# A change to a kernel

A Trainium2 kernel in raw Bass. Each change is traced through the code before it is run; then its result is given, and at the end why.

## The inputs

From the reference program:

~~~python
kernel_name = 'mk_rec_standalone_d1_rec_r8_ea7a4e'
_drawn_inputs = setup_inputs
def setup_inputs(seed: int=0):
    np.random.seed(seed)
    _w = jnp.asarray
    def _rec_inputs():
        import jax
        import jax.numpy as jnp
        _rk = jax.random.key(seed)
        r_input = -0.000520686 + 1.00062 * jax.random.normal(jax.random.fold_in(_rk, 1), (512, 64, 16), jnp.float32)
        return r_input
    r_input = _rec_inputs()
    def _L0_rec_setup():
        import jax, jax.numpy as jnp
        import numpy as np
        BATCH, FIELDS, EMBED = (256, 64, 16)
        LAYERS = [128, 128, 128]
        key = jax.random.key(seed)
        ks = jax.random.split(key, 7)
        inp = {'input': jax.random.normal(ks[0], (BATCH, FIELDS, EMBED), dtype=jnp.float32)}
        in_ch = [FIELDS * FIELDS, FIELDS * LAYERS[0], FIELDS * LAYERS[1]]
        for i, (cin, cout) in enumerate(zip(in_ch, LAYERS)):
            scale = 1.0 / np.sqrt(cin)
            inp[f'W{i}'] = jax.random.uniform(ks[1 + 2 * i], (cout, cin), jnp.float32, -scale, scale)
            inp[f'b{i}'] = jax.random.uniform(ks[2 + 2 * i], (cout,), jnp.float32, -scale, scale)
        return inp
    _L0_rec_all = _L0_rec_setup()
    _L0_rec_in = {k: v for k, v in _L0_rec_all.items() if k in ('W0', 'b0', 'W1', 'b1', 'W2', 'b2')}
    del _L0_rec_all
    return {'r_input': r_input, 'L0_rec_W0': _L0_rec_in['W0'], 'L0_rec_b0': _L0_rec_in['b0'], 'L0_rec_W1': _L0_rec_in['W1'], 'L0_rec_b1': _L0_rec_in['b1'], 'L0_rec_W2': _L0_rec_in['W2'], 'L0_rec_b2': _L0_rec_in['b2']}
def setup_inputs(seed=0):
    import zlib
    import numpy as np
    out = dict(_drawn_inputs(seed))
    spreads = {}
    factors = {}
    for name, (base, spread) in spreads.items():
        noise = np.random.default_rng([zlib.crc32(name.encode()), seed]).standard_normal(out[name].shape)
        drawn = base * np.exp(spread * noise) if base else spread * noise
        out[name] = jnp.asarray(drawn.astype(out[name].dtype))
    for name, factor in factors.items():
        out[name] = (out[name] * factor).astype(out[name].dtype)
    return out
~~~

## The kernel

This version passes the check below. Lines that stand in the diff are not repeated here, as marked.

~~~python
from contextlib import ExitStack
import concourse.bass as bass
from concourse import mybir
F32 = mybir.dt.float32
F32R = mybir.dt.float32r
ALU = mybir.AluOpType
ACT = mybir.ActivationFunctionType
AX = mybir.AxisListType
B, F, D = 512, 64, 16
O = 128
P = 128
L = 3
TILE_B = P // D
HALF = P // 2
HALF_B = TILE_B // 2
TILES = 4
GROUP = TILES * P
GROUP_B = TILES * TILE_B
GROUPS = B // GROUP_B
QUARTERS = 4
QG = GROUPS // QUARTERS
QB = B // QUARTERS
ZT = F // 4 + 1
ZLAST = F // 2
ZCOPIES = 3
UPPER_LOWER, LOWER_UPPER = slice(ZLAST, 2 * ZLAST), slice(2 * ZLAST, 3 * ZLAST)
ZSLOTS = 9
CF = 4
CHUNK = CF * O
CHUNKS = F // CF
YB = 4
HELPED = (1, 4, 7, 10, 13)
HN = len(HELPED)
SUMMED = tuple(c for c in range(CHUNKS) if c not in HELPED)
SN = CF * len(SUMMED)
HSLOTS = 3
POOL_STEPS = HN + 1
LAYER2_AT = 12
# ... lines 39 to 44 stand in the diff
AHEAD_AT = [9 + t * 46 // (ZT - 1) for t in range(ZT)]
LEFT_PARTS_AT = AHEAD_AT[-1] - 5
LEFT_LOWER_AT = AHEAD_AT[-1] - 4
# ... lines 48 to 57 stand in the diff
def last_in(t, slots):
    return max(range(t % slots, ZT, slots))
def cin_kernel(nc, x, w0, b0, w1, b1, w2, b2, out):
    with ExitStack() as ctx:
        def sb(name, shape, dt=F32):
            return ctx.enter_context(nc.sbuf_tensor(name, shape, dt))
        def ps(name, shape):
            return ctx.enter_context(nc.psum_tensor(name, shape, F32))
        def sem(name):
            return ctx.enter_context(nc.semaphore(name))
        w1h = sb("w1h", [P, CHUNKS, CHUNK], F32R)
        w1l = sb("w1l", [P, CHUNKS, CHUNK], F32R)
        w2t = sb("w2t", [P, F, O])
        gram = sb("gram", [P, F, QB])
        w0t = sb("w0t", [P, ZT - 1, O])
        w0left = sb("w0left", [P, O], F32R)
        z = sb("z", [P, ZSLOTS, GROUP])
        zleft = sb("zleft", [P, GROUP], F32R)
        xg = sb("xg", [P, GROUP])
        x1h = sb("x1h", [P, GROUP], F32R)
        x1l = sb("x1l", [P, GROUP], F32R)
        x0t = sb("x0t", [P, TILES, F])
        bd = sb("bd", [P, 2, GRAM + HALF_B])
        acc = sb("acc", [P, 2, CF, O])
        prod = sb("prod", [P, HSLOTS, CF, O])
# ... lines 83 to 88 stand in the diff
        b2c = sb("b2c", [P, 1])
        b0d = sb("b0d", [P, 1])
        b2d = sb("b2d", [P, 1])
        b1r = sb("b1r", [P, O])
        sums = sb("sums", [P, L, B])
        sums0, sums1 = sums[:, 0], sums[:, 1]
# ... lines 95 to 100 stand in the diff
            "p (r n) -> p r n", r=B // P)
        y = [ps(f"y{i}", [P, CHUNK]) for i in range(YB)]
        l0 = ps("l0", [P, GROUP])
        l2p = ps("l2p", [P, 2, CHUNK])
        xt = ps("xt", [P, TILES, F])
        l2 = xt[:].rearrange("p t f -> p (t f)")[:, 0:QB]
        w0_loaded = sem("w0_loaded")
        w1_loaded = sem("w1_loaded")
        w2_loaded = sem("w2_loaded")
        bias_loaded = sem("bias_loaded")
        ones_set = sem("ones_set")
        consts_made = sem("consts_made")
        pair_made = sem("pair_made")
        far_pair_made = sem("far_pair_made")
        bias_made = sem("bias_made")
        prep_made = sem("prep_made")
        wh_made = sem("wh_made")
        w2_turned = sem("w2_turned")
        w2_kept = sem("w2_kept")
        xg_loaded = sem("xg_loaded")
        b_loaded = [sem(f"b_loaded{i}") for i in range(ZSLOTS)]
        z_made = sem("z_made")
        left_made = sem("left_made")
        left_lowered = sem("left_lowered")
        z_used = sem("z_used")
        xt_made = sem("xt_made")
# ... lines 127 to 132 stand in the diff
        y_made = sem("y_made")
        y_used = [sem(f"y_used{i}") for i in range(YB)]
        acc_step = sem("acc_step")
        prod_made = sem("prod_made")
        pool_step = sem("pool_step")
        x2_made = sem("x2_made")
        l2p_made = sem("l2p_made")
        l2p_used = sem("l2p_used")
        l2_made = sem("l2_made")
        l2_used = sem("l2_used")
        sums_made = sem("sums_made")
        turned = sem("turned")
# ... lines 145 to 160 stand in the diff
            return sum(parted(what, r) for what, r, _ in steps)
        def uses(steps, bank):
            return sum(b == bank for _, _, b in steps)
        def weights(of_w1, what, r, bank, rows):
            if what == "w1":
                return of_w1[:, r, :], y[bank][:]
            return w0left[rows, :], y[bank][rows, 0:O]
        def z_rows(t):
            return P if t < ZT - 1 else ZCOPIES * ZLAST
        def tile_added(tile):
            return SN * tile + 2 * SN
        def x2_ready(tile):
            return tile + 3
        def layer2_ready(tile):
            return tile + 3
        def pool_at(tile, step):
            return POOL_STEPS * tile + (POOL_STEPS + 1 + step)
        FIRST, LAST = slice(0, TILES - 1), slice(TILES - 1, TILES)
        def columns(tiles):
            return slice(tiles.start * P, tiles.stop * P)
        def groups(engine, body):
            body(0, "first")
            for n in range(1, GROUPS - 1):
                body(n, "inner")
            body(GROUPS - 1, "last")
        block = ctx.enter_context(nc.Block())
        @block.sync
        def _(sp):
            def front(n, first):
                if first:
                    rows = x[0:GROUP_B]
                else:
                    rows = x[n * GROUP_B:(n + 1) * GROUP_B]
                    sp.wait_ge(z_made, ZT * n)
                    sp.wait_ge(xt_made, n)
                for half in range(2):
# ... lines 197 to 202 stand in the diff
                    elif not first:
                        sp.wait_ge(z_used, ZT * (n - 1) + (last_in(t, ZSLOTS) + 1))
# ... lines 205 to 215 stand in the diff
            for r in range(B // P):
                sp.wait_ge(outs_made[r % 2], r // 2 + 1)
                sp.dma_start(out[r * P:(r + 1) * P, :], outs[:, r, :]).then_inc(stored, 16)
            sp.wait_ge(stored, 16 * (B // P))
        def pair_weights(tensor_tensor, shifts):
            for s in shifts:
                to = s * F
                whole = F - s if s < F // 2 else ZLAST
                a = w0raw[:, s:s + (whole - 1) * (F + 1) + 1:F + 1]
                b = w0raw[:, s * F:s * F + (whole - 1) * (F + 1) + 1:F + 1]
                for copy in range(1 if s < F // 2 else ZCOPIES):
                    last = tensor_tensor(w0pair[:, to + copy * ZLAST:to + copy * ZLAST + whole], a, b, ALU.add)
                if s < F // 2:
                    r = F - s
                    a = w0raw[:, r * F:r * F + (s - 1) * (F + 1) + 1:F + 1]
                    b = w0raw[:, r:r + (s - 1) * (F + 1) + 1:F + 1]
                    last = tensor_tensor(w0pair[:, to + r:to + F], a, b, ALU.add)
            return last
        @block.gpsimd
        def _(pool):
# ... lines 236 to 255 stand in the diff
                pool.wait_ge(pool_step, pool_at(tile, h - 1))
                if h == 1:
                    pool.wait_ge(x2_made, x2_ready(tile - 1))
                    nc.gpsimd.tensor_tensor(pacc[:], prod[:, 0], prod[:, 1], ALU.add).then_inc(pool_step, 1)
                else:
                    nc.gpsimd.tensor_tensor(pacc[:], pacc[:], prod[:, h % HSLOTS], ALU.add).then_inc(pool_step, 1)
            def combine(tile, slot):
                pool.wait_ge(acc_step, tile_added(tile))
                pool.wait_ge(pool_step, pool_at(tile, HN - 1))
                nc.gpsimd.tensor_tensor(pacc[:], pacc[:], acc[:, slot], ALU.add).then_inc(pool_step, 1)
                pool.wait_ge(pool_step, pool_at(tile, HN))
                nc.gpsimd.tensor_tensor(pacc[:, 0:2], pacc[:, 0:2], pacc[:, 2:4], ALU.add).then_inc(pool_step, 1)
                pool.wait_ge(pool_step, pool_at(tile, HN + 1))
                pool.wait_ge(l2p_made, layer2_ready(tile - 2))
                nc.gpsimd.tensor_tensor(x2[:, slot], pacc[:, 0], pacc[:, 1], ALU.add).then_inc(x2_made, 1)
            def body(n, kind):
                ahead = iter(range(ZT))
# ... lines 273 to 280 stand in the diff
                        combine(tile - 1, (j - 1) % 2)
                    for h in range(1, HN):
                        products(h)
# ... lines 284 to 291 stand in the diff
        def _(act):
            act.sem_inc(l2p_used, 1)
# ... lines 294 to 314 stand in the diff
                    act.wait_ge(acc_step, tile_added((n - 1) * TILES + (tiles.stop - 1)))
# ... lines 316 to 330 stand in the diff
                               l2p[:, :, 0:GRAM].rearrange("p k (b f) -> p f k b", f=F))
                nc.scalar.copy(sums1[:, bass.ds(tile * TILE_B, TILE_B)].rearrange("p (k b) -> p k b", k=2),
                               l2p[:, :, GRAM:GRAM + HALF_B]).then_inc(l2p_used, 1)
            def quarter_out(q):
                act.wait_ge(l2_made, q)
                nc.scalar.activation(sums2_from_1[:, bass.ds(q * QB, QB)], l2, ACT.Identity,
                                     bias=b2d[:, 0:1]).then_inc(l2_used, 1)
            def w2_out(c):
                act.wait_ge(w2_turned, c + 1)
                nc.scalar.copy(w2t[:, CF * c:CF * c + CF, :], l2p[:, c % 2, :].rearrange("p (f o) -> p f o", o=O)) \
                    .then_inc(w2_kept, 1)
            def body(n, kind):
                act.wait_ge(x0t_made, 2 * n + 1)
                for e in range(TILES * CHUNKS):
# ... lines 345 to 351 stand in the diff
                        act.wait_ge(x0t_made, 2 * n + 2)
                    if c in HELPED:
                        multiply(tile, j, c)
                    if kind == "first" and W2_AT <= e - 1 < W2_AT + CHUNKS:
                        w2_out(e - 1 - W2_AT)
                    if c == LAYER2_AT + 1 and (kind != "first" or j > 0):
                        before = (n * TILES + (j - 1) + QG * TILES) % (QG * TILES) if kind != "first" else j - 1
                        layer2_out(tile - 1, before * TILE_B)
# ... lines 360 to 369 stand in the diff
                act.wait_ge(y_made, CHUNKS * tile + c + 1)
                before = h - HSLOTS if h >= HSLOTS else max(range(h, HN, HSLOTS))
                act.wait_ge(pool_step, pool_at(tile, max(before, 1) - (POOL_STEPS if h < HSLOTS else 0)))
                for k in range(CF):
                    f = CF * c + k
                    last = nc.scalar.activation(prod[:, h % HSLOTS, k, :], y[c % YB][:, k * O:(k + 1) * O],
                                                ACT.Copy, scale=x0t[:, j, f:f + 1])
# ... lines 377 to 388 stand in the diff
                                   y[bank][:].rearrange("p (t o) -> p t o", o=O)).then_inc(y_used[bank], 1)
# ... lines 390 to 398 stand in the diff
            quarter_out(QUARTERS)
            for r in range(0, B // P, 2):
                act.wait_ge(turned, r + 1)
                nc.scalar.copy(outs[:, r, :], y[r][:, 0:L * O]).then_inc(outs_made[0], 1)
        @block.vector
        def _(dve):
            dve.sem_inc(acc_step, SN)
            dve.wait_ge(w0_loaded, 16)
            nc.vector.tensor_copy(w0pair[:, 0:F], w0raw[:, 0:F * F:F + 1])
            for r in range(W0_STEPS):
                shifts = range(max(8 * r, 1), min(8 * r + 8, POOL_PAIRS))
                if shifts:
                    pair_weights(nc.vector.tensor_tensor, shifts).then_inc(pair_made, 1)
            dve.wait_ge(bias_loaded, 48)
            nc.vector.tensor_scalar(b0d[:], b0c[:], float(D), None, ALU.mult)
# ... lines 414 to 421 stand in the diff
                dve.wait_ge(own_made, 1)
                shape = [P, HALF_B, F]
                nc.vector.tensor_tensor(bd[:, j % 2, 0:GRAM].rearrange("p (b f) -> p b f", f=F),
                                        x0t[:, j, :].unsqueeze(1).to_broadcast(shape),
                                        own_half[:].unsqueeze(2).to_broadcast(shape), ALU.mult).then_inc(bd_made, 1)
# ... lines 427 to 432 stand in the diff
            def sum_elements(n):
                to = sums0[:, bass.ds(n * GROUP_B, GROUP_B)]
                nc.vector.tensor_reduce(to, l0[:].rearrange("p (b d) -> p b d", d=D), AX.X,
                                        ALU.add).then_inc(l0_used, 1)
            def add_fields(tile, j, c):
                m = SUMMED.index(c)
                if m == 0:
                    dve.wait_ge(x2_made, x2_ready(tile - 2))
                dve.wait_ge(y_made, CHUNKS * tile + c + 1)
                for k in range(CF):
                    f = CF * c + k
                    to, of = acc[:, j % 2, k, :], y[c % YB][:, k * O:(k + 1) * O]
                    if m > 0 and k % 2 == 0:
                        dve.wait_ge(acc_step, SN * tile + (SN + CF * (m - 1) + k + 2))
                    if m == 0 and k > 0:
                        ins = nc.vector.tensor_scalar(to, of, x0t[:, j, f:f + 1], None, ALU.mult)
                    else:
                        ins = nc.vector.scalar_tensor_tensor(out=to, in0=of, scalar=x0t[:, j, f:f + 1],
                                                             in1=b1r[:] if m == 0 else to,
                                                             op0=ALU.mult, op1=ALU.add)
                    ins.then_inc(acc_step, 1)
            def body(n, kind):
                dve.wait_ge(x0t_made, 2 * n + 1)
                for e in range(TILES * CHUNKS):
                    j, c = divmod(e, CHUNKS)
                    if e == LOWER_AT and kind != "first":
                        lower(n, LAST)
                    if e == SUM_AT and kind != "first":
                        sum_elements(n)
                    if e == CHUNKS * (TILES - 1):
                        dve.wait_ge(x0t_made, 2 * n + 2)
                    if c in SUMMED:
# ... lines 465 to 470 stand in the diff
                        lower(n + 1, FIRST)
            dve.wait_ge(consts_made, 1)
# ... lines 473 to 492 stand in the diff
            for r in range(1, B // P, 2):
                dve.wait_ge(turned, r + 1)
                nc.vector.tensor_copy(outs[:, r, :], y[r][:, 0:L * O]).then_inc(outs_made[1], 1)
        @block.tensor
        def _(pe):
            pe.sem_inc(l2p_made, 2)
            def by_parts(to, xh, xl, wh, wl, first, last, x_stationary):
                for k, (a, b) in enumerate(((xh, wh), (xh, wl), (xl, wh))):
                    stationary, moving = (a, b) if x_stationary else (b, a)
                    ins = nc.tensor.matmul(to, stationary, moving, start=(first and k == 0), stop=(last and k == 2))
# ... lines 503 to 515 stand in the diff
                last.then_inc(xt_made, 1)
            def turn_w2(c):
                if c >= 2:
                    pe.wait_ge(w2_kept, c - 1)
                for k in range(CF):
                    last = nc.tensor.transpose(l2p[:, c % 2, k * O:(k + 1) * O],
                                               w2raw.rearrange("o (h f) -> o f h", f=F)[:, CF * c + k, :], ident[:])
                last.then_inc(w2_turned, 1)
            def quarter(q, part, fields_kept):
                if part == 0:
                    pe.wait_ge(l2p_used, q * (QG * TILES) + 1)
                    pe.wait_ge(x0t_made, fields_kept)
                each = F // QUARTER_PARTS
                for f in range(part * each, (part + 1) * each):
                    last = nc.tensor.matmul(l2, w2t[:, f, :], gram[:, f, :], start=(f == 0), stop=(f == F - 1))
                if part == QUARTER_PARTS - 1:
                    last.then_inc(l2_made, 1)
            def layer2(tile, slot):
                pe.wait_ge(x2_made, x2_ready(tile))
                pe.wait_ge(bd_made, tile + 1)
                pe.wait_ge(l2p_used, tile + 1)
                for k in range(2):
                    half = slice(k * HALF, (k + 1) * HALF)
                    last = nc.tensor.matmul(l2p[:, k, 0:GRAM + HALF_B], x2[half, slot], bd[half, slot, :],
                                            start=True, stop=True)
                last.then_inc(l2p_made, 1)
            def chunk(tile, j, c):
                before, late = (c - YB) % CHUNKS, c < YB
                if before in HELPED:
                    value = HN * tile + (HN + HELPED.index(before) + 1) - (HN if late else 0)
                    pe.wait_ge(prod_made, value)
                else:
                    value = SN * tile + (SN + CF * SUMMED.index(before) + CF) - (SN if late else 0)
                    pe.wait_ge(acc_step, value)
                cols = slice(j * P, (j + 1) * P)
# ... lines 551 to 570 stand in the diff
                        last = nc.tensor.transpose(y[bank][0:rows, (t % 4) * O:(t % 4 + 1) * O],
                                                   w0pair[:, t * P:t * P + rows], ident[:])
                else:
                    raw = w1raw.rearrange("o (h f) -> o f h", f=F)
# ... lines 575 to 588 stand in the diff
                        pe.wait_ge(x0t_made, 2 * n + 2)
                        pe.wait_ge(l2_used, (n // QG if kind == "inner" else 0) + 1)
# ... lines 591 to 597 stand in the diff
                            pe.wait_ge(w2_kept, CHUNKS)
                        layer2(tile - 1, (j - 1) % 2)
# ... lines 600 to 610 stand in the diff
            layer2(GROUPS * TILES - 1, 1)
            for part in range(QUARTER_PARTS):
                quarter(QUARTERS, part, 2 * GROUPS)
            pe.wait_ge(sums_made, 1)
            pe.wait_ge(l2_used, QUARTERS + 1)
            for r in range(B // P):
                for k in range(L):
                    last = nc.tensor.transpose(y[r][:, k * O:(k + 1) * O], sums[:, k, r * P:(r + 1) * P], ident[:])
                last.then_inc(turned, 1)
_INS = ["r_input", "L0_rec_W0", "L0_rec_b0", "L0_rec_W1", "L0_rec_b1", "L0_rec_W2", "L0_rec_b2"]
_OUTS = [((B, L * O), "float32")]
def kernel(**inputs):
    import numpy as _np
    import concourse.bacc as _bacc
    from concourse import mybir as _mybir
    from concourse.bass_utils import run_bass_kernel_spmd as _run
    nc = _bacc.Bacc("TRN2", target_bir_lowering=False, num_devices=1)
    arrays, args = {}, []
    for name in _INS:
        a = _np.ascontiguousarray(inputs[name])
        arrays[f"in_{name}_dram"] = a
        args.append(nc.dram_tensor(f"in_{name}_dram", a.shape, _mybir.dt.from_np(a.dtype), kind="ExternalInput").ap())
    for i, (shape, dtype) in enumerate(_OUTS):
        dt = _mybir.dt.from_np(_np.dtype(dtype))
        args.append(nc.dram_tensor(f"out_{i}_dram", shape, dt, kind="ExternalOutput").ap())
    cin_kernel(nc, *args)
    r = _run(nc, [arrays], core_ids=[0])
    got = tuple(r.results[0][f"out_{i}_dram"] for i in range(len(_OUTS)))
    return got[0]
~~~

## The check

Each version is built for the chip and then run in the instruction-level simulator with its race detector on. The run must end, and the outputs must be finite and agree with the reference within bounds. A version can fail by a data race, a semaphore race, a deadlock, NaN or inf, wrong values, a read of memory that it has not written, or a refusal by the build. The simulator fills memory that was never written with NaN and refuses most reads of bytes that still belong to an earlier tile.

## Change 1, to the kernel above

~~~diff
--- before.py
+++ after.py
@@ -39,6 +39,7 @@
 OWN_AT = 11
 GRAM = HALF_B * F
 QUARTER_PARTS = 8
+W_PARTS = 8
 QUARTER_AT = [CHUNKS + 2 + k for k in range(QUARTER_PARTS)]
 LOWER_AT = 4
 SUM_AT = 6
@@ -48,10 +49,17 @@
 TURN_AT = LAYER2_AT + CHUNKS
 SPLIT_AT = AHEAD_AT[-1] + 1
 LOWER_AFTER = 3
-W2_AT = 10
-W1_LEAD = 3
-W2_LOADED_AT = 13
+W2_AT = 12
 POOL_PAIRS = 17
+EARLY = slice(0, P)
+LATER = slice(P, GROUP)
+LATER_AT = [t * 12 // ZT for t in range(ZT)]
+LATER_LEFT_PARTS_AT, LATER_LEFT_LOWER_AT = LATER_AT[-1] - 2, LATER_AT[-1] - 1
+LATER_UPPER_AT = LATER_AT[-1] + 1
+LATER_LOWER_AT = LATER_AT[-1] + 2
+LATER_PRODUCTS = (9, (2, 2, 2, 2, 0))
+AHEAD_FIRST_AT = [22 + t * 33 // (ZT - 1) for t in range(ZT)]
+PRODUCTS_FIRST_AT = ((0, 0, 0, 0, 0), (2, 1, 1, 1, 2), (2, 1, 2, 1, 2), (2, 0, 0, 0, 0))
 PRODUCTS_AT = ((2, 1, 1, 1, 1), (1, 1, 1, 1, 1), (1, 1, 1, 1, 0), (2, 0, 0, 0, 0))
 def zslot(t):
     return t % ZSLOTS
@@ -83,6 +91,7 @@
         pacc = sb("pacc", [P, CF, O])
         x2 = sb("x2", [P, 2, O])
         ident = sb("ident", [P, P])
+        turns = sb("turns", [F, P])
         own = sb("own", [P, TILE_B])
         own_half = sb("own_half", [P, HALF_B])
         b0c = sb("b0c", [P, 1])
@@ -95,6 +104,7 @@
         sums2_from_1 = sums[:].rearrange("p l b -> p (l b)")[:, 2 * B - QB:]
         w1raw = w2t[:].rearrange("p f o -> p (f o)")
         w2raw = gram[:].rearrange("p f b -> p (f b)")
+        zfirst = [prod[:, i] for i in range(HSLOTS)] + [acc[:, i] for i in range(2)]
         w0raw = w2raw[:, 0:F * F]
         w0pair = w2raw[:, F * F:F * F + ZT * P]
         outs = z[:].rearrange("p t n -> p (t n)")[:, 0:(B // P) * L * O].rearrange(
@@ -127,6 +137,12 @@
         x0t_made = sem("x0t_made")
         own_made = sem("own_made")
         bd_made = sem("bd_made")
+        turns_made = sem("turns_made")
+        early_turned = sem("early_turned")
+        early_z_made = sem("early_z_made")
+        early_left_made = sem("early_left_made")
+        early_left_lowered = sem("early_left_lowered")
+        early_l0_made = sem("early_l0_made")
         x1h_made = sem("x1h_made")
         x1l_made = sem("x1l_made")
         l0_used = sem("l0_used")
@@ -145,16 +161,10 @@
         outs_made = [sem("outs_made0"), sem("outs_made1")]
         stored = sem("stored")
         W0_STEPS = -(-ZT // 4)
-        def steps_before(lead):
-            steps = [("w0", r, r % YB) for r in range(W0_STEPS)]
-            for i in range(CHUNKS + lead):
-                if i < CHUNKS:
-                    steps.append(("w1", i, i % YB))
-                steps += [("l0", t, None) for t in range(ZT) if t * CHUNKS // ZT == i - lead]
-            return steps
-        PREP, PE_PREP = steps_before(0), steps_before(W1_LEAD)
+        PREP = [("w0", r, r % YB) for r in range(W0_STEPS)] + \
+            [("w1", i, (W0_STEPS + i) % YB) for i in range(CHUNKS)]
         def turned_in(steps):
-            return sum(what != "l0" for what, _, _ in steps)
+            return len(steps)
         def parted(what, r):
             return what == "w1" or (what, r) == ("w0", W0_STEPS - 1)
         def parted_in(steps):
@@ -197,6 +207,10 @@
                     sp.dma_start(xg[half * F:(half + 1) * F, :].rearrange("f (b d) -> f b d", d=D),
                                  rows.rearrange("b f d -> f b d")).then_inc(xg_loaded, 16)
                 sp.wait_ge(xg_loaded, 32 * n + 32)
+                cols = LATER if first else slice(0, GROUP)
+                if first:
+                    sp.wait_ge(w1_loaded, 16 * W_PARTS)
+                    sp.wait_ge(prep_made, W0_STEPS)
                 for t in range(ZT):
                     if t >= ZSLOTS:
                         sp.wait_ge(z_used, ZT * n + (t - ZSLOTS + 1))
@@ -205,11 +219,14 @@
                     shift, slot = 2 * t, zslot(t)
                     if t < ZT - 1:
                         for half in range(2):
-                            sp.dma_start(z[half * F:(half + 1) * F, slot, :],
-                                         xg[shift + half:shift + half + F, :]).then_inc(b_loaded[slot], 16)
+                            sp.dma_start(z[half * F:(half + 1) * F, slot, cols],
+                                         xg[shift + half:shift + half + F, cols]).then_inc(b_loaded[slot], 16)
                     else:
                         rows = z_rows(t)
-                        sp.dma_start(z[0:rows, slot, :], xg[shift:shift + rows, :]).then_inc(b_loaded[slot], 32)
+                        sp.dma_start(z[0:rows, slot, cols], xg[shift:shift + rows, cols]).then_inc(b_loaded[slot], 32)
+                    if first and t % 2 == 0 and t // 2 < W_PARTS:
+                        part = slice(t // 2 * F * O // W_PARTS, (t // 2 + 1) * F * O // W_PARTS)
+                        sp.dma_start(w2raw[:, part], w2[:, part]).then_inc(w2_loaded, 16)
             front(0, True)
             for n in range(1, GROUPS):
                 front(n, False)
@@ -236,20 +253,27 @@
             pool.sem_inc(pool_step, POOL_STEPS + 1)
             pool.sem_inc(x2_made, 2)
             nc.gpsimd.memset(ident[:], 0.0)
+            nc.gpsimd.memset(turns[:], 0.0)
             nc.gpsimd.memset(own[:], 1.0).then_inc(ones_set, 1)
             pool.wait_ge(ones_set, 1)
+            nc.gpsimd.affine_select(out=turns[:], in_=turns[:], compare_op=ALU.not_equal, fill=1.0, base=0,
+                                    pattern=[[-1, P]], channel_multiplier=1).then_inc(ones_set, 1)
+            pool.wait_ge(ones_set, 2)
+            nc.gpsimd.affine_select(out=turns[:], in_=turns[:], compare_op=ALU.not_equal, fill=1.0, base=F,
+                                    pattern=[[-1, P]], channel_multiplier=1).then_inc(turns_made, 1)
             nc.gpsimd.affine_select(out=ident[:], in_=ident[:], compare_op=ALU.not_equal, fill=1.0, base=0,
                                     pattern=[[-1, P]], channel_multiplier=1).then_inc(ones_set, 1)
             nc.gpsimd.affine_select(out=own[:], in_=own[:], compare_op=ALU.is_ge, fill=0.0, base=0,
                                     pattern=[[-D, TILE_B]], channel_multiplier=1).then_inc(ones_set, 1)
-            pool.wait_ge(ones_set, 3)
+            pool.wait_ge(ones_set, 4)
             nc.gpsimd.affine_select(out=own[:], in_=own[:], compare_op=ALU.is_ge, fill=0.0, base=D - 1,
                                     pattern=[[D, TILE_B]], channel_multiplier=-1).then_inc(consts_made, 1)
             def product(n, t):
                 slot, rows = zslot(t), z_rows(t)
+                cols = LATER if n == 0 else slice(0, GROUP)
                 of_group = len(range(slot, ZT, ZSLOTS))
                 pool.wait_ge(b_loaded[slot], 32 * (of_group * n + t // ZSLOTS + 1))
-                nc.gpsimd.tensor_tensor(z[0:rows, slot, :], z[0:rows, slot, :], xg[0:rows, :],
+                nc.gpsimd.tensor_tensor(z[0:rows, slot, cols], z[0:rows, slot, cols], xg[0:rows, cols],
                                         ALU.mult).then_inc(z_made, 1)
             def add_products(tile, h):
                 pool.wait_ge(prod_made, HN * tile + (HN + h + 1))
@@ -273,8 +297,11 @@
                 for j in range(TILES):
                     tile = n * TILES + j
                     def products(step):
-                        if kind != "last":
-                            for _ in range(PRODUCTS_AT[j][step]):
+                        if kind == "first" and j == 0:
+                            for _ in range(LATER_PRODUCTS[1][step]):
+                                product(0, next(later))
+                        elif kind != "last":
+                            for _ in range((PRODUCTS_FIRST_AT if kind == "first" else PRODUCTS_AT)[j][step]):
                                 product(n + 1, next(ahead))
                     products(0)
                     if kind != "first" or j > 0:
@@ -284,8 +311,9 @@
                         add_products(tile, h)
             pool.wait_ge(w0_loaded, 16)
             pair_weights(nc.gpsimd.tensor_tensor, range(POOL_PAIRS, F // 2 + 1)).then_inc(far_pair_made, 1)
-            for t in range(ZT):
-                product(0, t)
+            later = iter(range(ZT))
+            for _ in range(LATER_PRODUCTS[0]):
+                product(0, next(later))
             groups(pool, body)
             combine(GROUPS * TILES - 1, 1)
         @block.scalar
@@ -294,21 +322,23 @@
             act.sem_inc(l2_used, 1)
             act.sem_inc(prod_made, HN)
             def load(to, of, loaded):
-                part = F * O // 8
-                for k in range(8):
+                part = F * O // W_PARTS
+                for k in range(W_PARTS):
                     act.dma_start(to[:, k * part:(k + 1) * part], of[:, k * part:(k + 1) * part]).then_inc(loaded, 16)
             act.dma_start(w0raw, w0).then_inc(w0_loaded, 16)
             act.dma_start(b0c[:], b0.rearrange("(p a) -> p a", a=1)).then_inc(bias_loaded, 16)
             act.dma_start(b2c[:], b2.rearrange("(p a) -> p a", a=1)).then_inc(bias_loaded, 16)
             act.dma_start(b1r[:], b1.rearrange("(a o) -> a o", a=1).to_broadcast((P, O))).then_inc(bias_loaded, 16)
+            act.wait_ge(xg_loaded, 32)
             load(w1raw, w1, w1_loaded)
             def left_parts(n):
                 t = ZT - 1
                 rows = slice(0, z_rows(t))
+                cols = LATER if n == 0 else slice(0, GROUP)
                 act.wait_ge(z_made, ZT * n + t + 1)
-                if not isinstance(n, int) or n > 0:
+                if n > 0:
                     act.wait_ge(z_used, ZT * n)
-                nc.scalar.copy(zleft[rows, :], z[rows, zslot(t), :]).then_inc(left_made, 1)
+                nc.scalar.copy(zleft[rows, cols], z[rows, zslot(t), cols]).then_inc(left_made, 1)
             def fields(n, tiles, first):
                 act.wait_ge(xt_made, n + 1)
                 if not first:
@@ -316,15 +346,17 @@
                     act.wait_ge(prod_made, HN * TILES * n - HN * TILES + HN * (tiles.stop + 1))
                     act.wait_ge(bd_made, TILES * n - TILES + tiles.stop)
                 nc.scalar.copy(x0t[:, tiles, :], xt[:, tiles, :]).then_inc(x0t_made, 1)
-            def upper(n, tiles, first):
-                if tiles == FIRST:
+            def upper(n, tiles):
+                cols = columns(tiles)
+                if n == 0:
+                    cols = EARLY if tiles == FIRST else LATER
+                    act.wait_ge(*((early_l0_made, 1) if tiles == FIRST else (z_used, ZT)))
+                elif tiles == FIRST:
                     act.wait_ge(z_used, ZT * n + ZT)
                 else:
                     act.wait_ge(x1l_made, 2 * n + 1)
-                    if not first:
-                        act.wait_ge(y_made, CHUNKS * TILES * n)
-                nc.scalar.activation(x1h[:, columns(tiles)], l0[:, columns(tiles)], ACT.Identity,
-                                     bias=b0c[:, 0:1]).then_inc(x1h_made, 1)
+                    act.wait_ge(y_made, CHUNKS * TILES * n)
+                nc.scalar.activation(x1h[:, cols], l0[:, cols], ACT.Identity, bias=b0c[:, 0:1]).then_inc(x1h_made, 1)
             def layer2_out(tile, to):
                 act.wait_ge(l2p_made, layer2_ready(tile))
                 nc.scalar.copy(gram[:, :, bass.ds(to, TILE_B)].rearrange("p f (k b) -> p f k b", k=2),
@@ -345,7 +377,7 @@
                     j, c = divmod(e, CHUNKS)
                     tile = n * TILES + j
                     if e == 1 and kind != "first":
-                        upper(n, LAST, False)
+                        upper(n, LAST)
                     if e == 7 and kind != "first":
                         fields(n, LAST, False)
                     if e == CHUNKS * (TILES - 1):
@@ -360,10 +392,14 @@
                     if e == QUARTER_AT[-1] + 1 and kind == "inner":
                         if n % QG == 0:
                             quarter_out(n // QG)
+                    if kind == "first" and e == LATER_LEFT_PARTS_AT:
+                        left_parts(0)
+                    if kind == "first" and e == LATER_UPPER_AT:
+                        upper(0, LAST)
                     if e == LEFT_PARTS_AT and kind != "last":
                         left_parts(n + 1)
                     if e == SPLIT_AT and kind != "last":
-                        upper(n + 1, FIRST, False)
+                        upper(n + 1, FIRST)
                         fields(n + 1, FIRST, False)
             def multiply(tile, j, c):
                 h = HELPED.index(c)
@@ -377,12 +413,13 @@
                 last.then_inc(prod_made, 1)
             act.wait_ge(bias_loaded, 48)
             for k, (what, r, bank) in enumerate(PREP):
-                if what == "l0":
-                    if r == ZT - 1:
-                        left_parts(0)
-                    continue
-                if (what, r) == ("w1", W2_LOADED_AT):
-                    load(w2raw, w2, w2_loaded)
+                if (what, r) == ("w1", 0):
+                    act.wait_ge(early_z_made, W0_STEPS)
+                    nc.scalar.copy(zleft[0:z_rows(ZT - 1), EARLY],
+                                   zfirst[-1][0:z_rows(ZT - 1), 0, :]).then_inc(early_left_made, 1)
+                    for tiles in (FIRST, LAST):
+                        fields(0, tiles, True)
+                    upper(0, FIRST)
                 act.wait_ge(prep_made, turned_in(PREP[:k]) + 1)
                 if not parted(what, r):
                     nc.scalar.copy(w0t[:, 4 * r:4 * r + 4, :],
@@ -390,9 +427,6 @@
                     continue
                 part, of = weights(w1h, what, r, bank, slice(0, z_rows(ZT - 1)))
                 nc.scalar.copy(part, of).then_inc(wh_made, 1)
-            for tiles in (FIRST, LAST):
-                fields(0, tiles, True)
-                upper(0, tiles, True)
             act.wait_ge(bias_made, 1)
             groups(act, body)
             layer2_out(GROUPS * TILES - 1, (QG * TILES - 1) * TILE_B)
@@ -414,8 +448,9 @@
             nc.vector.tensor_scalar(b2d[:], b2c[:], float(D), None, ALU.mult).then_inc(bias_made, 1)
             def left_lower(n):
                 dve.wait_ge(left_made, n + 1)
-                part = zleft[LOWER_UPPER, :]
-                nc.vector.tensor_tensor(part, z[LOWER_UPPER, zslot(ZT - 1), :], part.bitcast(F32),
+                cols = LATER if n == 0 else slice(0, GROUP)
+                part = zleft[LOWER_UPPER, cols]
+                nc.vector.tensor_tensor(part, z[LOWER_UPPER, zslot(ZT - 1), cols], part.bitcast(F32),
                                         ALU.subtract).then_inc(left_lowered, 1)
             def own_rows(tile, j):
                 dve.wait_ge(l2p_made, layer2_ready(tile - 2))
@@ -427,6 +462,8 @@
             def lower(n, tiles):
                 dve.wait_ge(x1h_made, 2 * n + (1 if tiles == FIRST else 2))
                 cols = columns(tiles)
+                if n == 0:
+                    cols = EARLY if tiles == FIRST else LATER
                 nc.vector.scalar_tensor_tensor(out=x1l[:, cols], in0=l0[:, cols], scalar=b0c[:, 0:1],
                                                in1=x1h[:, cols].bitcast(F32), op0=ALU.add,
                                                op1=ALU.subtract).then_inc(x1l_made, 1)
@@ -465,6 +502,11 @@
                         add_fields(n * TILES + j, j, c)
                     if c == OWN_AT:
                         own_rows(n * TILES + j, j)
+                    if kind == "first" and e == LATER_LEFT_LOWER_AT:
+                        left_lower(0)
+                    if kind == "first" and e == LATER_LOWER_AT:
+                        lower(0, LAST)
+                        sum_elements(0)
                     if e == LEFT_LOWER_AT and kind != "last":
                         left_lower(n + 1)
                     if e == SPLIT_AT + LOWER_AFTER and kind != "last":
@@ -473,20 +515,28 @@
             for slot in range(2):
                 nc.vector.tensor_tensor(bd[:, slot, GRAM:GRAM + HALF_B], own[:, 0:HALF_B], own[:, HALF_B:TILE_B], ALU.add)
             nc.vector.tensor_tensor(own_half[:], own[:, 0:HALF_B], own[:, HALF_B:TILE_B], ALU.add).then_inc(own_made, 1)
+            dve.wait_ge(xg_loaded, 32)
+            for i in range(W0_STEPS):
+                tiles = range(4 * i, min(4 * i + 4, ZT))
+                rows, n = z_rows(tiles[-1]), len(tiles)
+                dve.wait_ge(early_turned, i + 1)
+                of = l2p[0:rows, i % 2, 0:n * P].rearrange("p (t c) -> p t c", c=P)
+                xs = xg[0:rows, EARLY].unsqueeze(1).to_broadcast([rows, n, P])
+                nc.vector.tensor_tensor(zfirst[i][0:rows, 0:n, :], of, xs, ALU.mult).then_inc(early_z_made, 1)
             for k, (what, r, bank) in enumerate(PREP):
-                if what == "l0":
-                    if r == ZT - 1:
-                        left_lower(0)
-                    continue
+                if (what, r) == ("w1", 0):
+                    dve.wait_ge(early_left_made, 1)
+                    part = zleft[LOWER_UPPER, EARLY]
+                    nc.vector.tensor_tensor(part, zfirst[-1][LOWER_UPPER, 0, :], part.bitcast(F32),
+                                            ALU.subtract).then_inc(early_left_lowered, 1)
+                if (what, r) == ("w1", 2):
+                    lower(0, FIRST)
                 if not parted(what, r):
                     continue
                 dve.wait_ge(wh_made, parted_in(PREP[:k]) + 1)
                 part, of = weights(w1l, what, r, bank, UPPER_LOWER)
                 whole, _ = weights(w1h, what, r, bank, UPPER_LOWER)
                 nc.vector.tensor_tensor(part, of, whole.bitcast(F32), ALU.subtract).then_inc(y_used[bank], 1)
-            lower(0, FIRST)
-            lower(0, LAST)
-            sum_elements(0)
             groups(dve, body)
             dve.wait_ge(l0_used, GROUPS)
             nc.vector.tensor_scalar(sums0, sums0, b0d[:, 0:1], None, ALU.add).then_inc(sums_made, 1)
@@ -503,13 +553,37 @@
                 return ins
             def layer0(n, t):
                 rows, slot = z_rows(t), zslot(t)
+                cols = LATER if n == 0 else slice(0, GROUP)
                 if t == ZT - 1:
                     pe.wait_ge(left_lowered, n + 1)
-                    nc.tensor.matmul(l0[:], w0left[0:rows, :], zleft[0:rows, :], start=False,
+                    nc.tensor.matmul(l0[:, cols], w0left[0:rows, :], zleft[0:rows, cols], start=False,
                                      stop=True).then_inc(z_used, 1)
                     return
                 pe.wait_ge(z_made, ZT * n + t + 1)
-                nc.tensor.matmul(l0[:], w0t[:, t, :], z[:, slot, :], start=(t == 0), stop=False).then_inc(z_used, 1)
+                nc.tensor.matmul(l0[:, cols], w0t[:, t, :], z[:, slot, cols], start=(t == 0),
+                                 stop=False).then_inc(z_used, 1)
+            def early_turn(i):
+                if i >= 2:
+                    pe.wait_ge(early_z_made, i - 1)
+                for t in range(4 * i, min(4 * i + 4, ZT)):
+                    rows, at = z_rows(t), (t % 4) * P
+                    for half in range(2):
+                        to = slice(half * F, min(half * F + F, rows))
+                        by = 2 * t + (half if t < ZT - 1 else half * F)
+                        last = nc.tensor.matmul(l2p[to, i % 2, at:at + P], turns[:, by:by + to.stop - to.start],
+                                                xg[0:F, EARLY], start=True, stop=True)
+                last.then_inc(early_turned, 1)
+            def early_layer0():
+                for t in range(ZT - 1):
+                    if t % 4 == 0:
+                        pe.wait_ge(early_z_made, t // 4 + 1)
+                        pe.wait_ge(y_used[(t // 4) % YB], 1)
+                    nc.tensor.matmul(l0[:, EARLY], w0t[:, t, :], zfirst[t // 4][:, t % 4, :], start=(t == 0), stop=False)
+                rows = z_rows(ZT - 1)
+                pe.wait_ge(y_used[(W0_STEPS - 1) % YB], uses(PREP[:W0_STEPS], (W0_STEPS - 1) % YB))
+                pe.wait_ge(early_left_lowered, 1)
+                nc.tensor.matmul(l0[:, EARLY], w0left[0:rows, :], zleft[0:rows, EARLY], start=False,
+                                 stop=True).then_inc(early_l0_made, 1)
             def turn_fields():
                 for j in range(TILES):
                     last = nc.tensor.transpose(xt[:, j, :], xg[0:F, j * P:(j + 1) * P], ident[0:F, 0:F])
@@ -551,20 +625,21 @@
                 by_parts(y[c % YB][:], x1h[:, cols], x1l[:, cols], w1h[:, c, :], w1l[:, c, :],
                          True, True, True).then_inc(y_made, 1)
             pe.wait_ge(consts_made, 1)
-            for k, (what, r, bank) in enumerate(PE_PREP):
+            pe.wait_ge(turns_made, 1)
+            pe.wait_ge(xg_loaded, 32)
+            for i in range(W0_STEPS):
+                early_turn(i)
+            turn_fields()
+            for k, (what, r, bank) in enumerate(PREP):
                 if what == "w0":
                     pe.wait_ge(pair_made, min(r, (POOL_PAIRS - 1) // 8) + 1)
                     if 8 * r + 8 > POOL_PAIRS:
                         pe.wait_ge(far_pair_made, 1)
-                if what == "l0":
-                    if r % 4 == 0:
-                        pe.wait_ge(y_used[(r // 4) % YB], uses(PE_PREP[:r // 4 + 1], (r // 4) % YB))
-                    layer0(0, r)
-                    continue
                 if (what, r) == ("w1", 0):
-                    pe.wait_ge(w1_loaded, 16 * 8)
-                if uses(PE_PREP[:k], bank):
-                    pe.wait_ge(y_used[bank], uses(PE_PREP[:k], bank))
+                    early_layer0()
+                    pe.wait_ge(w1_loaded, 16 * W_PARTS)
+                if uses(PREP[:k], bank):
+                    pe.wait_ge(y_used[bank], uses(PREP[:k], bank))
                 if what == "w0":
                     for t in range(4 * r, min(4 * r + 4, ZT)):
                         rows = z_rows(t)
@@ -575,14 +650,13 @@
                     for k4 in range(CF):
                         last = nc.tensor.transpose(y[bank][:, k4 * O:(k4 + 1) * O], raw[:, CF * r + k4, :], ident[:])
                 last.then_inc(prep_made, 1)
-            turn_fields()
             for i in range(YB):
-                pe.wait_ge(y_used[i], uses(PE_PREP, i))
+                pe.wait_ge(y_used[i], uses(PREP, i))
             def body(n, kind):
                 for e in range(TILES * CHUNKS):
                     j, c = divmod(e, CHUNKS)
                     tile = n * TILES + j
-                    if c == 0 and j in (0, TILES - 1):
+                    if c == 0 and j in (0, 1 if kind == "first" else TILES - 1):
                         pe.wait_ge(x1h_made, 2 * n + (2 if j else 1))
                         pe.wait_ge(x1l_made, 2 * n + (2 if j else 1))
                     if e == TURN_AT and kind != "last":
@@ -591,7 +665,7 @@
                     chunk(tile, j, c)
                     if kind == "first" and W2_AT <= e < W2_AT + CHUNKS:
                         if e == W2_AT:
-                            pe.wait_ge(w2_loaded, 16 * 8)
+                            pe.wait_ge(w2_loaded, 16 * W_PARTS)
                         turn_w2(e - W2_AT)
                     if c == LAYER2_AT and (kind != "first" or j > 0):
                         if kind == "first" and j == 1:
@@ -600,11 +674,16 @@
                     if e in QUARTER_AT and kind == "inner":
                         if n % QG == 0:
                             quarter(n // QG, QUARTER_AT.index(e), 2 * n + 2)
+                    if kind == "first":
+                        for t in range(ZT):
+                            if e == LATER_AT[t]:
+                                layer0(0, t)
                     if kind != "last":
-                        if e == AHEAD_AT[0]:
+                        at = AHEAD_FIRST_AT if kind == "first" else AHEAD_AT
+                        if e == at[0]:
                             pe.wait_ge(l0_used, n + 1)
-                        if e in AHEAD_AT:
-                            layer0(n + 1, AHEAD_AT.index(e))
+                        if e in at:
+                            layer0(n + 1, at.index(e))
                         if e == TURN_AT:
                             turn_fields()
             groups(pe, body)
~~~

### Trace

1. The hunks in order.
- Constants: `W_PARTS`, `W2_AT` 10→12, `EARLY` (columns 0:128), `LATER` (128:512), `LATER_AT`, first-group product and layer-0 schedules.
- New SBUF `turns` [64,128]. `zfirst` aliases prod 0..2 and acc 0..1. Six new semaphores.
- `PREP` loses its l0 entries, and w1 banks become `(W0_STEPS + i) % YB`.
- SP: group 0 loads only LATER columns of z, after `w1_loaded` and `prep_made`. It also loads w2 into `w2raw` (gram).
- Pool: builds `turns`, LATER products, first-group counts.
- ACT: w1 load waits on `xg_loaded`. Early left copy, fields and `upper` move into prep; later `left_parts` and `upper` move into the body.
- DVE: early products from l2p, early left lower, `lower` and `sum_elements` moved.
- PE: `early_turn`, `early_layer0`, layer0(0,t) inside the body, new waits.

2. `turns`. The first select puts 1 where p-m=0, the second where p-m+64=0, so `turns[k,m]`=1 for k = m mod 64. `ones_set` goes 1 (own memset), 2 (turns), 3 (ident), 4 (own). The waits at 1, 2 and 4 match these, and the second select reads turns after the wait at 2 in the same partitions. PE waits `turns_made` and `consts_made`.

3. `early_turn`. For t=0, `by` is 0 and 1. For t=15 it is 30 and 31, ending at column 95. For t=16 it is 32 (64 columns) and 96 (32 columns), ending at 128. Output row m of each half is x row (by+m) mod 64, which equals `xg[shift + half + m]` because xg holds x twice. Output starts are partitions 0 and 64, 128 columns inside one 2 KiB bank, K=64. Every matmul has start=True, so bits cleared for its neighbours do no harm: nothing accumulates there. Both halves share the row group, and the Trainium skill's PSUM page permits different column tiles in one bank.

4. l2p reuse. Turn i writes bank i%2. i=2 waits `early_z_made` 1, i=4 waits 3. DVE reads bank i%2 after `early_turned` i+1. Does `turn_w2(0)` overwrite step 4's bank 0 too soon? PE has passed `early_left_lowered`, which DVE raises after its step 4 product was consumed. Closed.

5. `zfirst`. Each view is [P,4,128]. Steps 0..3 fill four tiles over 128 rows; step 4 fills one over 96 rows, and the consumers read exactly 0:96. ACT copies after `early_z_made` 5, and DVE subtracts after `early_left_made`. Later, prod is written by ACT only after y_made≥2 and acc by DVE after y_made≥1. Those increments come from PE matmuls behind `early_layer0`, and the TensorE page says matmuls complete in program order. Pool touches prod only behind `prod_made`. Closed.

6. Prep circle. PREP banks: w0 on 0,1,2,3,0, then w1(0) on 1. `early_layer0` needs y_used[0..3]≥1, y_used[0]≥2 and `early_left_lowered`. The second y_used[0] increment is DVE's step 4, after ACT's `wh_made` 1. ACT then reaches (w1,0), needs `early_z_made` 5 and raises `early_left_made`; DVE answers. `fields` needs xt_made 1, issued before PREP. `upper(0, FIRST)` needs `early_l0_made`, which PE raises before w1(0). No cycle. Could y_used[0]≥1 be met by the wrong increment? Step 4's transposes themselves wait for the first one. No.

7. w2 load. It overwrites w0raw and w0pair. `prep_made` 5 covers the PE transposes, which waited `pair_made` up to 3 and `far_pair_made`. Even t from 0 to 14 gives all eight parts, 128 increments. t=14 needs z_used 6, and layer0(0,5) is at e=3, well before PE's wait at e=12. `w2t` holds w1raw, whose reads end in prep.

8. l0. Early accumulation starts at t=0 on columns 0:128. layer0(0,0) with start=True clears the bank's bits but not its data, per the PSUM page. The early group has finished, and `x1l_made`≥1 orders both ACT's and DVE's early reads before it. `LATER_AT` is 0,0,1,2,2,3,4,4,5,6,7,7,8,9,9,10,11. Group 1 waits `l0_used` 1, raised by `sum_elements(0)` at DVE e=13, behind `lower`, behind ACT's x1h_made 2. Closed.

9. Deadlock in tile 0? Pool products 0..8 need no reload. t=9,10 need z_used 1,2 (e=0). t=11,12 need 3,4 (e≤2). t=13,14 follow add h=1 (chunk 4) and serve e=9. t=15,16 follow add h=2 (chunk 7) and need z_used 7,8 (e=4), serving e=10,11. ACT at e=9 waits z_made 17, with chunk 7's multiply already behind it. DVE left_lower runs at e=10, PE t=16 at e=11, ACT upper at e=12, DVE lower at e=13, and PE needs x1h/x1l 2 at e=16. w2: turn c=2 at e=14 needs w2_kept 1, from ACT e=13; the last is kept at ACT e=28, from PE e=27, and the layer2 wait at e=28 is met. Chunk 14 needs only chunk 10's multiply. Closed.

10. Group 1 ahead. `AHEAD_FIRST_AT` is 22,24,26,…,52,55, 17 distinct values. Products are 7+8+2=17. t=5,6 follow the tile-1 chunk 10 addition (e=26) and are needed at 32,34. t=9 follows combine(1) (e=31), needed at 40. t=10,11 follow e=36, needed at 42,44. t=13,14 follow e=42, needed at 48,50. t=15,16 follow e=45, needed at 52,55. Reload t=16 needs z_used 25, layer0(1,7) at e=36. ACT's LEFT_PARTS_AT=50 and DVE's 51 precede 55. No hold-up.

11. xg overwrite by front(1). It waits z_made 17 and xt_made 1. Are DVE's early reads ordered before it? Products 9 and up need z_used, hence PE's `early_z_made` and `early_left_lowered` waits. Yes. xg_loaded≥32 waits on ACT, DVE and PE are passed before that too; ACT's is ordered by w1_loaded.

12. Column bookkeeping. x1h and x1l: EARLY serves tile 0, LATER tiles 1..3, and PE waits for 2 at j=1. Later groups keep FIRST/LAST, and counts 2n+1 and 2n+2 are unchanged. zleft early columns are read by `early_layer0`, and `left_parts(1)` waits z_used 17. z's first 128 columns are first used after front(1) fills them. Growth is 512 bytes per partition on about 186 KiB.

13. No fault was found. The riskiest access is the alias of prod and acc as `zfirst`, closed by the y_made waits behind `early_layer0`. Next is the 9+8 product schedule, closed by the z_used counts of step 9 and by chunk 7's multiply standing before ACT's wait for z_made 17. What remains is whether the builder takes the K=64, M=32 output at partition 64. The forecast is a pass.

Verdict before the run: it passes the check (chance of passing: 86 in 100).

### Result

The version passed the check. It also gave the right result on a Trainium2 chip.

## Why change 1 passed

A near version deadlocked:

~~~text
DeadlockException: Deadlock detected!
simulate(): machine quiescent with 42 timeline(s) still parked — deadlock:
  core 0 I-1035: parked on SemWait { wait: SyncWait { sync_type: semaphore, id: 146, ant_name: Some("prod_made"), wait_mode: sem_ge_imm, wait_value: Some(9), wait_reg: None }, receive_overhead_ns: 8 }
  core 0 I-107: parked on SemWait { wait: SyncWait { sync_type: semaphore, id: 123, ant_name: Some("z_made"), wait_mode: sem_ge_imm, wait_value: Some(17), wait_reg: None }, receive_overhead_ns: 0 }
[cut]
~~~

From that version to this one:

~~~diff
--- before.py
+++ after.py
@@ -58,5 +58,5 @@
 LATER_UPPER_AT = LATER_AT[-1] + 1
 LATER_LOWER_AT = LATER_AT[-1] + 2
-LATER_PRODUCTS = (8, (2, 2, 2, 2, 1))
+LATER_PRODUCTS = (9, (2, 2, 2, 2, 0))
 AHEAD_FIRST_AT = [22 + t * 33 // (ZT - 1) for t in range(ZT)]
 PRODUCTS_FIRST_AT = ((0, 0, 0, 0, 0), (2, 1, 1, 1, 2), (2, 1, 2, 1, 2), (2, 0, 0, 0, 0))
~~~

The tightest place is tile 0 on Pool. ACT's `left_parts(0)` runs at e = 9 (`LATER_LEFT_PARTS_AT` = 11 - 2) and waits `z_made` 17, so all 17 first-group products must be made before ACT reaches chunk 10. `LATER_PRODUCTS = (9, (2, 2, 2, 2, 0))` gives 9 products before the body and 8 in steps 0 to 3. The last two (t = 15, 16) follow `add_products(0, 2)`, which needs `prod_made` 5 + 2 + 1 = 8. ACT's chunk 7 multiply raises that before e = 9.

The near version's `(8, (2, 2, 2, 2, 1))` also totals 17, but leaves t = 16 to step 4, after `add_products(0, 3)`. That addition waits `prod_made` 9, raised only by the chunk 10 multiply, which stands behind ACT's wait for `z_made` 17. The message prints parked waits with exactly these counts, on `prod_made` 9 and `z_made` 17. The rule comes from the code: each engine's program meets its blocking waits in order, so these two waits close a cycle. The message agrees with it but does not name the engines: SP's `front(1)` also waits `z_made` 17, so that printed line may belong to an engine held up behind the cycle.

The reloads do not close another cycle: t = 16 needs `z_used` 8, from `layer0(0, 7)` at e = 4.

The trace in hindsight. The forecast was right. Step 9 decided it: it placed t = 15 and 16 after the chunk 7 addition and noted that ACT's wait for `z_made` 17 has "chunk 7's multiply already behind it". That is the dependency the near version breaks. Step 13 ranked the `zfirst` alias above this schedule; the near run shows the schedule to be one product away from deadlock.

One detail of step 3 is false: for the second half of t=16 the row is `xg[shift + 64 + m]`, not `xg[shift + half + m]`; the `by` of 96 given there is right, so nothing else changes. The recounts hold: `LATER_AT`, `AHEAD_FIRST_AT`, 7 + 8 + 2 = 17, `z_used` 25 at e = 36, and about 186 KiB per partition.

The result settles step 13's doubt: the build takes the M=32 output at partition 64.

To carry over. When products are spread over steps that alternate with waiting additions, check not only that the counts add up but which `prod_made` value stands before the last product, and whether the engine that raises it is already parked on that product's count.
